# A change to a kernel

A Trainium2 kernel in Tile for eight cores. Each change is traced through the code before it is run; then its result is given, and at the end why.

## The inputs

From the reference program:

~~~python
kernel_name = 'mk_conv_seq_d2_conv_nhwc256_c2f12c'
~~~

The reference program's inputs, by name, type and shape, before any split over the cores:

~~~text
x: bfloat16 [4, 64, 64, 256]
L0_conv_Wf: bfloat16 [256, 32]
L0_conv_bf: bfloat16 [32]
L0_conv_Wg: bfloat16 [256, 32]
L0_conv_bg: bfloat16 [32]
L0_conv_Wh: bfloat16 [256, 128]
L0_conv_bh: bfloat16 [128]
L0_conv_Wo: bfloat16 [128, 256]
L0_conv_bo: bfloat16 [256]
L1_conv_Wq: bfloat16 [256, 256]
L1_conv_Wk: bfloat16 [256, 256]
L1_conv_Wv1: bfloat16 [256, 256]
L1_conv_Wv2: bfloat16 [256, 256]
L1_conv_Wo: bfloat16 [256, 256]
L1_conv_ln_agg_g: bfloat16 [256]
L1_conv_ln_agg_b: bfloat16 [256]
L1_conv_W1: bfloat16 [256, 512]
L1_conv_b1: bfloat16 [512]
L1_conv_W2: bfloat16 [512, 256]
L1_conv_b2: bfloat16 [256]
L1_conv_ln_out_g: bfloat16 [256]
L1_conv_ln_out_b: bfloat16 [256]
~~~

## The kernel

This version passes the check below.

~~~python
import numpy as np
from concourse import bass, mybir
from concourse.libnrt import PhysicalAddress, get_dma_mask_from_physical, logical_to_physical_core_id
from concourse.kernels.custom_comms.operand import DstId, remote_transfer
BF = mybir.dt.bfloat16
F32 = mybir.dt.float32
ALU = mybir.AluOpType
ACTF = mybir.ActivationFunctionType
POOL = mybir.EngineType.Pool
SP = mybir.EngineType.SP
PEE = mybir.EngineType.PE
ACTE = mybir.EngineType.Activation
DVEE = mybir.EngineType.DVE
def input_shard_spec():
    return {"x": (("core_a", "core_b"), None, None, None)}
def _xfer(dst_phys, mask, sem, src, dst):
    pa = PhysicalAddress.from_phys(dst_phys)
    return remote_transfer(
        dst_ids=[DstId(rid=pa.rid, pnc=pa.pnc)], dma_engine_mask=mask, remote_sem=sem.sem, src=src, dst=dst
    )
def _exchange(tc, cc, sem, pairs):
    per = 16 // len(pairs)
    for arm in tc.SwitchCoreId([POOL], n=128):
        me = arm.pa.phys
        free = get_dma_mask_from_physical(me, me ^ 1)
        eng = [e for e in range(16) if free >> e & 1]
        ts = []
        for k, (src, dst) in enumerate(pairs):
            mask = sum(1 << e for e in eng[k * per:(k + 1) * per])
            ts.append(_xfer(me ^ 1, mask, sem, src, dst))
        cc.remote_dma_fused(ts)
    return per * len(pairs)
def _gather_out(tc, cc, sem, src, dst_of_rank, store, acquire):
    for arm in tc.SwitchCoreId([POOL, SP], n=512):
        me = arm.pa.phys
        r = arm.logical % 8
        if r == 0:
            cc.wait_inc(sem, 7 * 8, acquire=acquire)
            store()
            continue
        root = logical_to_physical_core_id(arm.logical - r, arm.node_id_4, trn_type="TRN2")
        free = get_dma_mask_from_physical(me, root)
        eng = [e for e in range(16) if free >> e & 1][:8]
        cc.remote_dma_fused([_xfer(root, sum(1 << e for e in eng), sem, src, dst_of_rank(r))])
def kernel(tc, ins, outs):
    nc = tc.nc
    V, S, G, T = nc.vector, nc.scalar, nc.gpsimd, nc.tensor
    out = outs[0]
    pid = nc.sync.partition_id()
    h = pid % 2
    NP = 8
    stage = [nc.dram_tensor(f"stage{t}", [256, 2, 4, 256], BF) for t in range(NP)]
    from contextlib import ExitStack
    st = ExitStack()
    wp = st.enter_context(tc.sbuf_pool(name="w", bufs=1))
    bigp = st.enter_context(tc.sbuf_pool(name="big", bufs=1))
    sc = ExitStack()
    scp = sc.enter_context(tc.sbuf_pool(name="sc", bufs=1))
    l0 = ExitStack()
    lp = l0.enter_context(tc.sbuf_pool(name="l0", bufs=1, side="right"))
    pp = l0.enter_context(tc.sbuf_pool(name="pp", bufs=4, side="right"))
    xlp = l0.enter_context(tc.sbuf_pool(name="xl", bufs=1, side="right"))
    x = ins["x"]
    xsb = [xlp.tile([128, 16, 256], BF, name=f"xsb{rh}") for rh in range(2)]
    offs = [h * 32, 32 - h * 32]
    for rh in range(2):
        for ch in range(2):
            src = x[0, bass.ds(offs[rh], 32), bass.ds(offs[ch], 32), :].rearrange("(t r) c d -> r c t d", r=2)
            for r in range(2):
                p0 = r * 64 + ch * 32
                nc.sync.dma_start(out=xsb[rh][p0:p0 + 32, :, :], in_=src[r])
    def load(name, shape, src, dt=BF, eng=None):
        t = wp.tile(shape, dt, name=name)
        (eng or nc.gpsimd).dma_start(out=t[:], in_=src)
        return t
    def w3(k):
        return ins[k][:, :].rearrange("(a p) d -> p a d", p=128)
    def col(k):
        return ins[k][:].rearrange("(a p) -> p a", p=128)
    def row(k):
        return ins[k][:].rearrange("(o d) -> o d", o=1)
    identd = nc.inline_tensor(np.eye(128, dtype=np.float32), name="identd")
    identf = load("identf", [128, 128], identd[:, :], dt=F32)
    wf1 = load("wf1", [128, 2, 32], w3("L0_conv_Wf"))
    wg1 = load("wg1", [128, 2, 32], w3("L0_conv_Wg"))
    bfr = load("bfr", [1, 32], row("L0_conv_bf"))
    bgr = load("bgr", [1, 32], row("L0_conv_bg"))
    wh = load("wh", [128, 2, 128], w3("L0_conv_Wh"))
    wo0 = load("wo0", [128, 256], ins["L0_conv_Wo"][:, :])
    bh = load("bh", [128, 1], ins["L0_conv_bh"][:].rearrange("(d o) -> d o", o=1))
    bo = load("bo", [128, 2], col("L0_conv_bo"))
    wq = load("wq", [128, 2, 256], w3("L1_conv_Wq"))
    wk = load("wk", [128, 2, 256], w3("L1_conv_Wk"))
    wv1 = load("wv1", [128, 2, 256], w3("L1_conv_Wv1"))
    wv2 = load("wv2", [128, 2, 256], w3("L1_conv_Wv2"))
    wo1 = load("wo1", [128, 2, 256], w3("L1_conv_Wo"))
    w1 = load("w1", [128, 2, 512], w3("L1_conv_W1"))
    w2 = load("w2", [128, 4, 256], w3("L1_conv_W2"))
    b1 = load("b1", [128, 4], col("L1_conv_b1"))
    g1 = load("g1", [128, 2], col("L1_conv_ln_agg_g"))
    bb1 = load("bb1", [128, 2], col("L1_conv_ln_agg_b"))
    bb1r = load("bb1r", [1, 256], row("L1_conv_ln_agg_b"))
    b2r = load("b2r", [1, 256], row("L1_conv_b2"))
    g2b = load("g2b", [128, 256], row("L1_conv_ln_out_g").to_broadcast([128, 256]))
    b2b = load("b2b", [128, 256], row("L1_conv_ln_out_b").to_broadcast([128, 256]))
    ms = ExitStack()
    ms.enter_context(tc.manual_schedule(engines={PEE, ACTE, DVEE, POOL}))
    ident = wp.tile([128, 128], BF, name="ident")
    V.tensor_copy(ident[:], identf[:])
    wf = wp.tile([128, 2, 4, 32], BF, name="wf")
    wg = wp.tile([128, 2, 4, 32], BF, name="wg")
    V.tensor_copy(wf[:], wf1[:].unsqueeze(2).to_broadcast([128, 2, 4, 32]))
    V.tensor_copy(wg[:], wg1[:].unsqueeze(2).to_broadcast([128, 2, 4, 32]))
    bff = wp.tile([128, 1], F32, name="bff")
    bgf = wp.tile([128, 1], F32, name="bgf")
    ones_row = wp.tile([1, 128], BF, name="ones_row")
    V.memset(ones_row[:], 1.0)
    epst = wp.tile([128, 1], F32, name="epst")
    G.memset(epst[:], 1e-5)
    b1f = wp.tile([128, 4], F32, name="b1f")
    bop = wp.tile([128, 2], F32, name="bop")
    brow = wp.tile([1, 256], BF, name="brow")
    dg1 = wp.tile([128, 2, 256], BF, name="dg1")
    idc = wp.tile([128, 2, 256], BF, name="idc")
    w1g = wp.tile([128, 2, 512], BF, name="w1g")
    wo1c = wp.tile([128, 2, 256], BF, name="wo1c")
    w2c = wp.tile([128, 4, 256], BF, name="w2c")
    def setup_idc():
        V.memset(idc[:], -1.0 / 256.0)
        for a in range(2):
            V.tensor_scalar_add(out=idc[:, a, a * 128:(a + 1) * 128], in0=identf[:], scalar1=-1.0 / 256.0)
    def setup_g():
        for a in range(2):
            V.tensor_scalar_mul(out=dg1[:, a, :], in0=idc[:, a, :], scalar1=g1f[:, a:a + 1])
            V.tensor_scalar_mul(out=w1g[:, a, :], in0=w1[:, a, :], scalar1=g1f[:, a:a + 1])
    def setup_brow():
        V.tensor_copy(g1f[:], g1[:])
        bsum = wp.tile([1, 256], F32, name="bsum")
        V.tensor_add(out=bsum[:], in0=b2r[:], in1=bb1r[:])
        bs1 = wp.tile([1, 1], F32, name="bs1")
        V.reduce_sum(out=bs1[:], in_=bsum[:], axis=mybir.AxisListType.X)
        V.tensor_scalar_mul(out=bs1[:], in0=bs1[:], scalar1=1.0 / 256.0)
        V.tensor_scalar_sub(out=brow[:], in0=bsum[:], scalar1=bs1[:])
    def centre(src, dst, n, sm):
        def f1():
            V.reduce_sum(out=sm[:], in_=src[:], axis=mybir.AxisListType.X)
            V.tensor_scalar_mul(out=sm[:], in0=sm[:], scalar1=1.0 / 256.0)
        def f2():
            for k in range(n):
                V.tensor_scalar_sub(out=dst[:, k, :], in0=src[:, k, :], scalar1=sm[:, k:k + 1])
        return [f1, f2]
    g1f = wp.tile([128, 2], F32, name="g1f")
    sm2 = wp.tile([128, 2], F32, name="sm2")
    sm4 = wp.tile([128, 4], F32, name="sm4")
    setup_parts = [setup_idc, setup_brow, setup_g] + centre(wo1, wo1c, 2, sm2) + centre(w2, w2c, 4, sm4)
    Xo = [scp.tile([128, 2, 8, 64], BF, name=f"Xo{q}") for q in range(4)]
    Xt = [scp.tile([128, 2, 8, 64], BF, name=f"Xt{q}") for q in range(4)]
    Xc = bigp.tile([128, 2, 32, 2, 64], BF, name="Xc")
    Xco = bigp.tile([128, 2, 32, 2, 32], BF, name="Xco")
    qT = scp.tile([128, 2, 32, 64], BF, name="qT")
    kT = scp.tile([128, 2, 64, 64], BF, name="kT")
    Bt = bigp.tile([128, 32, 256], BF, name="Bt")
    cc = st.enter_context(
        tc.collective(
            replica_groups=[list(range(8))],
            shared_outs=[t[:] for t in Xt] + [r[:, :, :, :] for r in stage],
            sems=4 + NP,
        )
    )
    xT = lp.tile([128, 2, 4096], BF, name="xT")
    Fr = lp.tile([128, 4096], BF, name="Fr")
    Gr = lp.tile([128, 2048], BF, name="Gr")
    Vt = lp.tile([128, 32, 130], BF, name="Vt")
    V.memset(Vt[:, :, 128:130], 1.0)
    QB = scp.tile([128, 2, 64, 4, 32], BF, name="QB")
    G.memset(QB[:], 0.0)
    def late_bias():
        ptmp = xtile()
        for a in range(2):
            T.matmul(ptmp[:, a:a + 1], lhsT=wo0[:, a * 128:(a + 1) * 128], rhs=bh[:], start=True, stop=True)
        V.tensor_add(out=bop[:], in0=ptmp[:, 0:2], in1=bo[:])
        ptmp2 = xtile()
        for f in range(4):
            for a in range(2):
                T.matmul(ptmp2[:, f:f + 1], lhsT=w1[:, a, f * 128:(f + 1) * 128], rhs=bb1[:, a:a + 1], start=a == 0, stop=a == 1)
        V.tensor_add(out=b1f[:], in0=ptmp2[:, 0:4], in1=b1[:])
    def unit(u):
        c0 = u * 512
        def tr():
            pt = xtile(BF, 1024)
            for a in range(2):
                for k in range(4):
                    t = u * 4 + k
                    T.transpose(pt[:, a * 512 + k * 128:a * 512 + (k + 1) * 128], xsb[t // 16][:, t % 16, a * 128:(a + 1) * 128], ident[:])
            (S.copy if u == 1 else V.tensor_copy)(xT[:, :, c0:c0 + 512], pt[:].rearrange("p (a c) -> p a c", a=2))
        def fg(w, dst):
            def f():
                pf = xtile()
                for a in range(2):
                    T.matmul(pf[:], lhsT=w[:, a].rearrange("p r d -> p (r d)"), rhs=xT[:, a, c0:c0 + 512], start=a == 0, stop=a == 1)
                if dst is Fr:
                    V.tensor_scalar_add(out=dst[:, c0:c0 + 512], in0=pf[:], scalar1=bff[:])
                else:
                    V.tensor_scalar(out=dst[:, c0:c0 + 512], in0=pf[:], scalar1=bgf[:], scalar2=0.25, op0=ALU.add, op1=ALU.mult)
            return f
        def v():
            pv = xtile()
            for k in range(4):
                d = c0 + k * 128
                for a in range(2):
                    T.matmul(pv[:, k * 128:(k + 1) * 128], lhsT=xT[:, a, d:d + 128], rhs=wh[:, a, :], start=a == 0, stop=a == 1)
            (S.copy if u < 2 else V.tensor_copy)(Vt[:, u * 4:u * 4 + 4, 0:128], pv[:].rearrange("p (k v) -> p k v", k=4))
        gs = [fg(wg, Gr)] if u < 4 else []
        return [tr, fg(wf, Fr)] + gs + [v]
    psX = l0.enter_context(tc.psum_pool(name="psX", bufs=2))
    psS = l0.enter_context(tc.psum_pool(name="psS", bufs=2))
    psO = l0.enter_context(tc.psum_pool(name="psO", bufs=1))
    def xtile(dt=F32, n=512):
        return psX.tile([128, n], dt, name="xb")
    def proj_qk(w, dst, q, g):
        def f():
            pq = xtile()
            for a in range(2):
                T.matmul(pq[:], lhsT=w[:, a, g * 128:(g + 1) * 128], rhs=Xo[q][:, a].rearrange("p r c -> p (r c)"), start=a == 0, stop=a == 1)
            V.tensor_copy(dst[:, g, q * 8:q * 8 + 8, :].rearrange("p r c -> p (r c)"), pq[:])
        return f
    def spread_q(q, g):
        def f():
            for hh in range(4):
                sl = slice(32 * hh, 32 * hh + 32)
                cp = G.tensor_copy
                if q == 3:
                    cp = (S.copy, S.copy, V.tensor_copy, G.tensor_copy)[hh]
                cp(QB[sl, g, :, hh, q * 8:q * 8 + 8], qT[sl, g, q * 8:q * 8 + 8, :].rearrange("p i l -> p l i"))
        return f
    def proj_b(q, m):
        def f():
            pb = xtile()
            for j in range(2):
                for a in range(2):
                    r = m * 4 + j * 2
                    T.matmul(pb[:, j * 256:(j + 1) * 256], lhsT=Xo[q][:, a, r:r + 2, :].rearrange("p r c -> p (r c)"), rhs=wv1[:, a, :], start=a == 0, stop=a == 1)
            r0 = q * 8 + m * 4
            for k in range(2):
                for rep in range(2):
                    (S.copy if q == 3 else V.tensor_copy)(Bt[64 * rep:64 * rep + 64, r0 + k:r0 + k + 3:2, :], pb[64 * k:64 * k + 64, :].rearrange("p (j d) -> p j d", j=2))
        return f
    def proj_k_other(q, g):
        def f():
            pk = xtile()
            r0 = 32 + q * 8
            for a in range(2):
                T.matmul(pk[:], lhsT=wk[:, a, g * 128:(g + 1) * 128], rhs=Xc[:, a, :, :, r0:r0 + 8].rearrange("p j s r -> p r s j"), start=a == 0, stop=a == 1)
            V.tensor_copy(kT[:, g, r0:r0 + 8, :].rearrange("p r c -> p (r c)"), pk[:])
        return f
    def relayout_other(qt):
        for s in range(2):
            for a in range(2):
                V.tensor_copy(Xc[:, a, :, s, 32 + qt * 8:32 + qt * 8 + 8].rearrange("p j r -> p r j"), Xt[qt][:, a, :, (1 - s) * 32:(1 - s) * 32 + 32])
    def relayout_own(dst, q, a, eng):
        eng(dst[:, a, :, :, q * 8:q * 8 + 8].rearrange("p j s r -> p r s j"), Xo[q][:, a].rearrange("p r (s j) -> p r s j", s=2))
    groups = []
    for qt in range(4):
        k = 0
        while k < 32:
            nk = 2
            groups.append((qt, list(range(k, k + nk))))
            k += nk
    stiles = {}
    def emit_S(n):
        qt, gk = groups[n]
        s = psS.tile([128, 2, 512], F32, name="s")
        for i, kt in enumerate(gk):
            T.matmul(s[:, i, :], lhsT=Fr[:, kt * 128:(kt + 1) * 128], rhs=Gr[:, qt * 512:(qt + 1) * 512], start=True, stop=True)
        stiles[n] = s
    ons, onTs = {}, {}
    def normalise_q(qt, o):
        rD = lp.tile([128, 2, 2, 1], F32, name="rD", bufs=2)
        o4 = o[:, :, 0:258].rearrange("p b (c v) -> p b c v", c=2)
        V.reciprocal(rD[:], o4[:, :, :, 128:129])
        on = lp.tile([128, 2, 2, 128], BF, name="on", bufs=2)
        V.tensor_mul(out=on[:], in0=o4[:, :, :, 0:128], in1=rD[:].to_broadcast([128, 2, 2, 128]))
        ons[qt] = on
    def finish_q(qt):
        q0 = qt * 512
        def f1():
            pt = xtile(BF, 512)
            for c in range(4):
                T.transpose(pt[:, c * 128:(c + 1) * 128], ons[qt][:, c // 2, c % 2, :], ident[:])
            onT = lp.tile([128, 512], BF, name="onT", bufs=2)
            V.tensor_copy(onT[:], pt[:])
            onTs[qt] = onT
        def f2(a):
            def f():
                y = xtile()
                T.matmul(y[:], lhsT=wo0[:, a * 128:(a + 1) * 128], rhs=onTs[qt][:], start=True, stop=True)
                V.scalar_tensor_tensor(out=Xo[qt][:, a].rearrange("p r c -> p (r c)"), in0=y[:], scalar=bop[:, a:a + 1], in1=xT[:, a, q0:q0 + 512], op0=ALU.add, op1=ALU.add)
            return f
        def f3():
            n = _exchange(tc, cc, cc.sems[qt], [(Xo[qt][:], Xt[qt][:])])
            cc.wait_inc(cc.sems[qt], n, acquire=[Xt[qt][:]])
            for a in range(2):
                if qt == 3:
                    relayout_own(Xc, qt, a, S.copy)
                else:
                    relayout_own(Xc, qt, a, G.tensor_copy)
                    relayout_own(Xco, qt, a, G.tensor_copy)
        chain = [[f1], [f2(0)], [f2(1), f3]]
        chain += [[proj_qk(wq, qT, qt, g)] for g in range(2)]
        chain += [[proj_qk(wk, kT, qt, g)] for g in range(2)]
        for g in range(2):
            chain[3 + g].append(spread_q(qt, g))
        bs = [proj_b(qt, m) for m in range(2)]
        return chain, bs
    def other_q(qt):
        return [[lambda: relayout_other(qt)]] + [[proj_k_other(qt, g)] for g in range(2)]
    sched = {}
    def at(n, fs):
        sched.setdefault(n, []).extend(fs)
    for u in range(2, 8):
        us = unit(u)
        n0 = (u - 2) * 2
        at(n0, us[:1])
        at(n0 + 1, us[1:])
    at(13, [late_bias])
    for k, f in enumerate(setup_parts):
        at((28, 29, 30, 44, 45, 46, 47)[k], [f])
    for qt in range(3):
        chain, bs = finish_q(qt)
        n0 = 16 * (qt + 1)
        for k, c in enumerate(chain):
            at(n0 + 1 + k, c)
        for k, b in enumerate(bs):
            at(n0 + 9 + k, [b])
        if qt > 0:
            oth = other_q(qt - 1)
            at(n0 + 6, oth[0])
            for k, c in enumerate(oth[1:]):
                at(n0 + 11 + k, c)
    def early_bias():
        pb = xtile()
        for k, r in enumerate((bfr, bgr)):
            rr = wp.tile([1, 4, 32], BF, name=f"brr{k}")
            V.tensor_copy(rr[:], r[:].unsqueeze(1).to_broadcast([1, 4, 32]))
            T.matmul(pb[:, k:k + 1], lhsT=rr[:].rearrange("p a b -> p (a b)"), rhs=ones_row[:, 0:1], start=True, stop=True)
        V.tensor_copy(bff[:], pb[:, 0:1])
        V.tensor_copy(bgf[:], pb[:, 1:2])
    for u in range(2):
        for k, f in enumerate(unit(u)):
            f()
            if u == 0 and k == 0:
                early_bias()
    emit_S(0)
    emit_S(1)
    for n, (qt, gk) in enumerate(groups):
        p = pp.tile([128, 2, 512], BF, name="p")
        S.activation(p[:], stiles.pop(n)[:], ACTF.Exp)
        if n + 2 < len(groups):
            emit_S(n + 2)
        if gk[0] == 0:
            o = psO.tile([128, 2, 512], F32, name="o")
        for i, kt in enumerate(gk):
            for c in range(4):
                T.matmul(o[:, c // 2, (c % 2) * 129:(c % 2) * 129 + 129], lhsT=p[:, i, c * 128:(c + 1) * 128], rhs=Vt[:, kt, 0:129], start=kt == 0 and c % 2 == 0, stop=kt == 31 and c % 2 == 1)
        if gk[-1] == 31:
            normalise_q(qt, o)
        for f in sched.get(n, []):
            f()
    chain, last_b = finish_q(3)
    oth = other_q(2)
    oth[0][0]()
    order = [chain[0], oth[1], chain[1], oth[2], chain[2], chain[3], chain[4], chain[5], chain[6]]
    for c in order:
        for f in c:
            f()
    l0.close()
    mp = st.enter_context(tc.sbuf_pool(name="l1", bufs=1, side="right"))
    yp = st.enter_context(tc.sbuf_pool(name="y", bufs=4, side="right"))
    ps2 = st.enter_context(tc.psum_pool(name="ps2", bufs=2))
    ps1 = st.enter_context(tc.psum_pool(name="ps1", bufs=2))
    psH = st.enter_context(tc.psum_pool(name="psH", bufs=1))
    Ct = mp.tile([128, 32, 256], BF, name="Ct")
    E = mp.tile([128, 2, 2, 64, 32], BF, name="E")
    EBs = [mp.tile([128, 2, 2, 2, 128], BF, name=f"EB{k}") for k in range(3)]
    for eb in EBs:
        G.memset(eb[:], 0.0)
    def one(dt=F32, n=512):
        return ps1.tile([128, n], dt, name="one")
    def proj_b_last(m):
        pb = one()
        for j in range(2):
            for a in range(2):
                r = m * 4 + j * 2
                T.matmul(pb[:, j * 256:(j + 1) * 256], lhsT=Xo[3][:, a, r:r + 2, :].rearrange("p r c -> p (r c)"), rhs=wv1[:, a, :], start=a == 0, stop=a == 1)
        for k in range(2):
            for rep in range(2):
                S.copy(Bt[64 * rep:64 * rep + 64, 24 + m * 4 + k:24 + m * 4 + k + 3:2, :], pb[64 * k:64 * k + 64, :].rearrange("p (j d) -> p j d", j=2))
    def proj_k_last(g):
        pk = one()
        for a in range(2):
            T.matmul(pk[:], lhsT=wk[:, a, g * 128:(g + 1) * 128], rhs=Xc[:, a, :, :, 56:64].rearrange("p j s r -> p r s j"), start=a == 0, stop=a == 1)
        S.copy(kT[:, g, 56:64, :].rearrange("p r c -> p (r c)"), pk[:])
    def proj_c(m, eng):
        pc = one()
        for k in range(2):
            j2 = m * 2 + k
            for a in range(2):
                T.matmul(pc[:, k * 256:(k + 1) * 256], lhsT=Xc[:, a, j2].rearrange("p s l -> p (s l)"), rhs=wv2[:, a, :], start=a == 0, stop=a == 1)
        dst = Ct[:, m * 2:m * 2 + 2, :].rearrange("p i d -> p (i d)")
        if eng == 0:
            V.tensor_copy(dst, pc[:])
        else:
            S.copy(dst, pc[:])
    def scores(g, lb):
        s = ps2.tile([128, 16, 2, 32], F32, name="two")
        for li in range(16):
            l = lb * 16 + li
            T.matmul(s[:, li].rearrange("p s j -> p (s j)"), lhsT=QB[:, g, l].rearrange("p h i -> p (h i)"), rhs=kT[:, g, l, :], start=True, stop=True)
        S.activation(E[:, g, :, lb * 16:lb * 16 + 16, :].rearrange("p s l j -> p l s j"), s[:], ACTF.Exp, scale=float(1.0 / np.sqrt(32.0)))
    ytiles = {}
    pool_pieces = {t: 1 for t in (2, 3, 4, 5, 6, 7, 8, 9, 10, 11, 12, 13)}
    def emit_Y(t, pool=False):
        pcs = [(j2l, ih) for j2l in range(2) for ih in range(2)]
        k = 4 - pool_pieces.get(t, 0)
        for (j2l, ih) in pcs[k:] if pool else pcs[:k]:
            Y = (ypp if pool else yp if t % 3 == 0 else y2p).tile([128, 16, 256], BF, name="Yp" if pool else "Y")
            j2 = t * 2 + j2l
            (G if pool else V).tensor_mul(out=Y[:], in0=Bt[:, ih * 16:ih * 16 + 16, :], in1=Ct[:, j2:j2 + 1, :].to_broadcast([128, 16, 256]))
            ytiles[(t, j2l, ih)] = Y
    Zp = psH.tile([128, 2, 64], F32, name="hbank")
    def zsum(g, lb):
        for li in range(16):
            l = lb * 16 + li
            T.matmul(Zp[:, g], lhsT=ident[:], rhs=E[:, g, :, l, :], start=l == 0, stop=l == 63)
    proj_b_last(0)
    proj_b_last(1)
    relayout_other(3)
    for a in range(2):
        relayout_own(Xco, 3, a, G.tensor_copy)
    scores(0, 0)
    proj_c(0, 0)
    proj_c(1, 0)
    emit_Y(0)
    for g in range(2):
        proj_k_last(g)
    scores(0, 1)
    scores(1, 0)
    scores(1, 1)
    zsum(0, 0)
    zsum(0, 1)
    scores(0, 2)
    scores(0, 3)
    scores(1, 2)
    scores(1, 3)
    for m in range(2, 8):
        proj_c(m, 1)
    for g in range(2):
        for lb in range(2 * (1 - g), 4):
            zsum(g, lb)
    rZ = mp.tile([128, 128], F32, name="rZ")
    V.reciprocal(rZ[:], Zp[:].rearrange("p g j -> p (g j)"))
    rZb = mp.tile([128, 2, 2, 32], BF, name="rZb")
    V.tensor_copy(rZb[:].rearrange("p g s j -> p (g s j)"), rZ[:])
    for m in range(8, 16):
        proj_c(m, 1)
    for g in range(2):
        for s in range(2):
            V.tensor_mul(out=E[:, g, s], in0=E[:, g, s], in1=rZb[:, g, s:s + 1, :].to_broadcast([128, 64, 32]))
    sc.close()
    sp_ = st.enter_context(tc.sbuf_pool(name="sm", bufs=2))
    y2p = st.enter_context(tc.sbuf_pool(name="y2", bufs=5))
    ypp = st.enter_context(tc.sbuf_pool(name="yp", bufs=2))
    eps = 1e-5
    INV = 1.0 / 16.0
    def square(src, ss):
        junk = sp_.tile([128, 256], BF, name="junk")
        S.activation(junk[:], src, ACTF.Square, scale=INV, accum_out=ss)
    def rstd(ss):
        sd = sp_.tile([128, 2], F32, name="sd", bufs=4)
        S.activation(sd[:], ss[:], ACTF.Sqrt, bias=epst[:])
        rs = sp_.tile([128, 2], F32, name="rs", bufs=4)
        V.reciprocal(rs[:], sd[:])
        return rs
    def emit_T(t):
        pt = ps1.tile([128, 2, 2, 128], BF, name="one")
        for j2l in range(2):
            for g in range(2):
                T.transpose(pt[:, j2l, g, :], E[:, g, :, :, t * 2 + j2l].rearrange("p s l -> p (s l)"), ident[:])
        eb = EBs[t % 3]
        for s in range(2):
            ps_ = slice(64 * s, 64 * s + 64)
            S.copy(eb[ps_, :, :, s, :], pt[ps_])
    OTs, hns, hnTs, hss, mss = {}, {}, {}, {}, {}
    hbank = psH.tile([128, 2, 256], F32, name="hbank")
    mbank = psH.tile([128, 2, 256], F32, name="mbank")
    def emit_contr(t):
        PO = ps2.tile([128, 2, 4, 2, 2, 32], F32, name="two")
        eb = EBs[t % 3]
        for j2l in range(2):
            for ih in range(2):
                Y = ytiles.pop((t, j2l, ih))
                for ii in range(16):
                    i = ih * 16 + ii
                    for g in range(2):
                        T.matmul(PO[:, j2l, :, g, :, i].rearrange("p h s -> p s h"), lhsT=Y[:, ii, g * 128:(g + 1) * 128], rhs=eb[:, j2l, g].rearrange("p s (h i) -> p s h i", h=4)[:, :, :, i], start=True, stop=True)
        OT = sp_.tile([128, 2, 2, 64], BF, name="OT")
        for hh in range(4):
            sl = slice(32 * hh, 32 * hh + 32)
            S.copy(OT[sl].rearrange("p g j t -> p j g t"), PO[sl, :, hh].rearrange("p j g s i -> p j g (s i)"))
        OTs[t] = OT
    def emit_Wo(t):
        OT = OTs.pop(t)
        H = hbank[:, t % 2, :]
        for g in range(2):
            T.matmul(H, lhsT=OT[:, g].rearrange("p j t -> p (j t)"), rhs=wo1c[:, g, :], start=g == 0, stop=False)
        for a in range(2):
            T.matmul(H, lhsT=Xco[:, a, t * 2:t * 2 + 2].rearrange("p j s i -> p (j s i)"), rhs=idc[:, a, :], start=False, stop=a == 1)
        if t % 2 == 0:
            hss[t // 2] = sp_.tile([128, 2], F32, name="hss", bufs=4)
        square(H, hss[t // 2][:, t % 2:t % 2 + 1])
    def emit_hn(P):
        rs = rstd(hss.pop(P))
        for k in range(2):
            hn = sp_.tile([128, 256], BF, name="hn", bufs=4)
            S.mul(hn[:], hbank[:, k, :], rs[:, k:k + 1])
            hns[P * 2 + k] = hn
    def emit_hT(t):
        hn = hns.pop(t)
        if t % 2 == 0:
            hnTs[t // 2] = sp_.tile([128, 2, 2, 128], BF, name="hnT", bufs=3)
        hnT = hnTs[t // 2]
        ptr = ps1.tile([128, 2, 128], BF, name="one")
        for a in range(2):
            T.transpose(ptr[:, a, :], hn[:, a * 128:(a + 1) * 128], ident[:])
        S.copy(hnT[:, :, t % 2, :], ptr[:])
    Rs, zs = {}, {}
    def emit_M1(P):
        hnT = hnTs[P]
        R = sp_.tile([128, 4, 256], BF, name="R")
        for fp in range(2):
            m1 = one()
            for k in range(2):
                f = fp * 2 + k
                for a in range(2):
                    T.matmul(m1[:, k * 256:(k + 1) * 256], lhsT=w1g[:, a, f * 128:(f + 1) * 128], rhs=hnT[:, a].rearrange("p a b -> p (a b)"), start=a == 0, stop=a == 1)
            for k in range(2):
                f = fp * 2 + k
                S.activation(R[:, f, :], m1[:, k * 256:(k + 1) * 256], ACTF.Relu, bias=b1f[:, f:f + 1])
        Rs[P] = R
    def emit_M2(t):
        P, k = t // 2, t % 2
        R, hnT = Rs[P], hnTs[P]
        M = mbank[:, t % 2, :]
        for f in range(4):
            T.matmul(M, lhsT=R[:, f, k * 128:(k + 1) * 128], rhs=w2c[:, f, :], start=f == 0, stop=False)
        T.matmul(M, lhsT=ones_row[:], rhs=brow[:], start=False, stop=False)
        for a in range(2):
            T.matmul(M, lhsT=hnT[:, a, k, :], rhs=dg1[:, a, :], start=False, stop=a == 1)
        if k == 0:
            mss[P] = sp_.tile([128, 2], F32, name="mss", bufs=4)
        square(M, mss[P][:, k:k + 1])
    def emit_z(P):
        rs = rstd(mss.pop(P))
        z3 = sp_.tile([128, 2, 256], BF, name="z3", bufs=3)
        z = sp_.tile([128, 2, 256], BF, name="z")
        z2 = z
        for k in range(2):
            S.mul(z[:, k, :], mbank[:, k, :], rs[:, k:k + 1])
        e = V
        e.tensor_mul(out=z2[:], in0=z[:], in1=g2b[:].unsqueeze(1).to_broadcast([128, 2, 256]))
        e.tensor_add(out=z3[:], in0=z2[:], in1=b2b[:].unsqueeze(1).to_broadcast([128, 2, 256]))
        zs[P] = z3
        emit_out(P)
    def emit_out(P):
        z3 = zs.pop(P)
        def store():
            for j2l in range(2):
                for s in range(2):
                    p0 = j2l * 64 + s * 32
                    c0 = P * 4 + j2l + s * 32
                    nc.sync.dma_start(out=out[0, 0:32, c0:c0 + 3:2, :], in_=z3[p0:p0 + 32])
            ov = out[:, :, :, :].rearrange("b (p r) (s j) d -> p b r s j d", p=2, s=2)
            sv = stage[P][:, :, :, :].rearrange("(b p r) s j d -> p b r s (j d)", b=4, p=2)
            nc.sync.dma_start(out=ov[0, 1:4, :, :, P * 4:P * 4 + 4, :].rearrange("b r s j d -> b r s (j d)"), in_=sv[0, 1:4])
            for s in range(2):
                nc.sync.dma_start(out=ov[1, :, :, 1 - s, P * 4:P * 4 + 4, :].rearrange("b r j d -> b r (j d)"), in_=sv[1, :, :, s, :])
        def dst_of_rank(r):
            b, hp = r // 2, r % 2
            v = stage[P][b * 64 + hp * 32:b * 64 + hp * 32 + 32, :, :, :]
            return v.rearrange("i s (t j) d -> j s i t d", t=2)
        _gather_out(tc, cc, cc.sems[4 + P], z3[:], dst_of_rank, store, [stage[P][:, :, :, :]])
    emit_T(0)
    N = 16
    for t in range(N + 5):
        even = t % 2 == 0
        if t + 2 < N:
            emit_Y(t + 2, pool=True)
        if not even and 0 <= t - 3 < N:
            emit_hn((t - 3) // 2)
        if even and 0 <= t - 6 < N:
            emit_z((t - 6) // 2)
        if t + 1 < N:
            emit_Y(t + 1)
            emit_T(t + 1)
        if t < N:
            emit_contr(t)
        if 0 <= t - 1 < N:
            emit_Wo(t - 1)
        if not even and 0 <= t - 3 < N:
            emit_hT(t - 3)
            emit_hT(t - 2)
        if even and 0 <= t - 4 < N:
            emit_M1((t - 4) // 2)
        if not even and 0 <= t - 5 < N:
            emit_M2(t - 5)
            emit_M2(t - 4)
    ms.close()
    st.close()
~~~

## The check

Each version is built for the chip and then run in the instruction-level simulator with its race detector on. The run must end, and the outputs must be finite and agree with the reference within bounds. A version can fail by a data race, a semaphore race, a deadlock, NaN or inf, wrong values, a read of memory that it has not written, or a refusal by the build. The simulator fills memory that was never written with NaN and refuses most reads of bytes that still belong to an earlier tile. Tile gives a tile its slot at its first write; tiles of one tag take their slots in the order in which the code first writes them, while other ready work may be reordered; a deadlock over slots is found when the kernel is built.

## Change 1, to the kernel above

~~~diff
--- before.py
+++ after.py
@@ -46,8 +46,7 @@
     nc = tc.nc
     V, S, G, T = nc.vector, nc.scalar, nc.gpsimd, nc.tensor
     out = outs[0]
-    pid = nc.sync.partition_id()
-    h = pid % 2
+    hs = [nc.sync.partition_id() % 2, nc.scalar.partition_id() % 2]
     NP = 8
     stage = [nc.dram_tensor(f"stage{t}", [256, 2, 4, 256], BF) for t in range(NP)]
     from contextlib import ExitStack
@@ -62,13 +61,16 @@
     xlp = l0.enter_context(tc.sbuf_pool(name="xl", bufs=1, side="right"))
     x = ins["x"]
     xsb = [xlp.tile([128, 16, 256], BF, name=f"xsb{rh}") for rh in range(2)]
-    offs = [h * 32, 32 - h * 32]
-    for rh in range(2):
+    def load_x(rh, t0, t1):
         for ch in range(2):
-            src = x[0, bass.ds(offs[rh], 32), bass.ds(offs[ch], 32), :].rearrange("(t r) c d -> r c t d", r=2)
+            eng, h = ((nc.sync, hs[0]), (nc.scalar, hs[1]))[ch]
+            o = (h * 32, 32 - h * 32)
+            src = x[0, bass.ds(o[rh], 32), bass.ds(o[ch], 32), :].rearrange("(t r) c d -> r c t d", r=2)
             for r in range(2):
                 p0 = r * 64 + ch * 32
-                nc.sync.dma_start(out=xsb[rh][p0:p0 + 32, :, :], in_=src[r])
+                eng.dma_start(out=xsb[rh][p0:p0 + 32, t0:t1, :], in_=src[r][:, t0:t1, :])
+    load_x(0, 0, 16)
+    load_x(1, 0, 16)
     def load(name, shape, src, dt=BF, eng=None):
         t = wp.tile(shape, dt, name=name)
         (eng or nc.gpsimd).dma_start(out=t[:], in_=src)
@@ -113,6 +115,7 @@
     V.tensor_copy(wg[:], wg1[:].unsqueeze(2).to_broadcast([128, 2, 4, 32]))
     bff = wp.tile([128, 1], F32, name="bff")
     bgf = wp.tile([128, 1], F32, name="bgf")
+    bgq = wp.tile([128, 1], F32, name="bgq")
     ones_row = wp.tile([1, 128], BF, name="ones_row")
     V.memset(ones_row[:], 1.0)
     epst = wp.tile([128, 1], F32, name="epst")
@@ -192,13 +195,20 @@
                 for k in range(4):
                     t = u * 4 + k
                     T.transpose(pt[:, a * 512 + k * 128:a * 512 + (k + 1) * 128], xsb[t // 16][:, t % 16, a * 128:(a + 1) * 128], ident[:])
-            (S.copy if u == 1 else V.tensor_copy)(xT[:, :, c0:c0 + 512], pt[:].rearrange("p (a c) -> p a c", a=2))
+            pv = pt[:].rearrange("p (a c) -> p a c", a=2)
+            if u < 2:
+                V.tensor_copy(xT[:, 0, c0:c0 + 512], pv[:, 0])
+                S.copy(xT[:, 1, c0:c0 + 512], pv[:, 1])
+            else:
+                V.tensor_copy(xT[:, :, c0:c0 + 512], pv)
         def fg(w, dst):
             def f():
                 pf = xtile()
                 for a in range(2):
                     T.matmul(pf[:], lhsT=w[:, a].rearrange("p r d -> p (r d)"), rhs=xT[:, a, c0:c0 + 512], start=a == 0, stop=a == 1)
-                if dst is Fr:
+                if u < 2 and dst is Gr:
+                    S.activation(dst[:, c0:c0 + 512], pf[:], ACTF.Identity, bias=bgq[:], scale=0.25)
+                elif dst is Fr:
                     V.tensor_scalar_add(out=dst[:, c0:c0 + 512], in0=pf[:], scalar1=bff[:])
                 else:
                     V.tensor_scalar(out=dst[:, c0:c0 + 512], in0=pf[:], scalar1=bgf[:], scalar2=0.25, op0=ALU.add, op1=ALU.mult)
@@ -345,13 +355,17 @@
             T.matmul(pb[:, k:k + 1], lhsT=rr[:].rearrange("p a b -> p (a b)"), rhs=ones_row[:, 0:1], start=True, stop=True)
         V.tensor_copy(bff[:], pb[:, 0:1])
         V.tensor_copy(bgf[:], pb[:, 1:2])
-    for u in range(2):
-        for k, f in enumerate(unit(u)):
-            f()
-            if u == 0 and k == 0:
-                early_bias()
+        V.tensor_scalar_mul(out=bgq[:], in0=bgf[:], scalar1=0.25)
+    u0, u1 = unit(0), unit(1)
+    u0[0]()
+    early_bias()
+    u0[1]()
+    u0[2]()
     emit_S(0)
     emit_S(1)
+    for f in (u1[0], u0[3], u1[1], u1[2]):
+        f()
+    sched[0].insert(0, u1[3])
     for n, (qt, gk) in enumerate(groups):
         p = pp.tile([128, 2, 512], BF, name="p")
         S.activation(p[:], stiles.pop(n)[:], ACTF.Exp)
@@ -591,28 +605,28 @@
         _gather_out(tc, cc, cc.sems[4 + P], z3[:], dst_of_rank, store, [stage[P][:, :, :, :]])
     emit_T(0)
     N = 16
-    for t in range(N + 5):
+    for t in range(N + 4):
         even = t % 2 == 0
         if t + 2 < N:
             emit_Y(t + 2, pool=True)
-        if not even and 0 <= t - 3 < N:
-            emit_hn((t - 3) // 2)
-        if even and 0 <= t - 6 < N:
-            emit_z((t - 6) // 2)
+        if not even and 0 <= t - 5 < N:
+            emit_z((t - 5) // 2)
         if t + 1 < N:
             emit_Y(t + 1)
             emit_T(t + 1)
-        if t < N:
-            emit_contr(t)
+        if not even and 0 <= t - 3 < N:
+            emit_hn((t - 3) // 2)
         if 0 <= t - 1 < N:
             emit_Wo(t - 1)
         if not even and 0 <= t - 3 < N:
             emit_hT(t - 3)
             emit_hT(t - 2)
         if even and 0 <= t - 4 < N:
-            emit_M1((t - 4) // 2)
-        if not even and 0 <= t - 5 < N:
-            emit_M2(t - 5)
             emit_M2(t - 4)
+            emit_M2(t - 3)
+        if t < N:
+            emit_contr(t)
+        if not even and 0 <= t - 3 < N:
+            emit_M1((t - 3) // 2)
     ms.close()
     st.close()
~~~

### Trace

1. The diff, in order.
 - Input load: `hs` holds a partition id per issuing engine. `load_x` puts ch=0 on sync and ch=1 on scalar, same `xsb` rows, t 0..16.
 - `bgq` [128,1] F32 is added in `wp`.
 - `tr()` for u<2: the copy to `xT` is split, half on vector and half on scalar.
 - `fg` for u<2, Gr: `S.activation(... Identity, bias=bgq[:], scale=0.25)`.
 - Prologue: unit 0 and unit 1 parts are interleaved with `emit_S(0)`, `emit_S(1)`; `u1[3]` moves to `sched[0]`.
 - Last loop: N+4 trips; `emit_z` at odd t with t-5; `emit_hn` now after `emit_Y(t + 1)`/`emit_T(t + 1)`; `emit_Wo`, `emit_hT` and `emit_M2` now before `emit_contr(t)`; `emit_M1` after it at odd t. Touches hbank, mbank, tags "one", "Y", "hn", "hnT", "R", "z3".

2. Load. Is every row of `xsb` still written? `p0 = r * 64 + ch * 32` gives 0, 32, 64, 96, each 32 rows and 16 t. `o[rh]` and `o[ch]` repeat the old `offs`, with h read on the engine that issues. These are plain copies from SP and ACT, both of which the Trainium skill's DMA page names as hardware-generated queues. Full coverage, same bytes.

3. `bgq`. Who writes it before its read? `early_bias()` ends with `V.tensor_scalar_mul(out=bgq[:], in0=bgf[:], scalar1=0.25)`, and it runs before `u0[2]()`, the first Gr part. Value: 0.25·pf + 0.25·b equals the vector form (pf + b)·0.25. ScalarE reads PSUM and writes SBUF bf16, which is legal.

4. `tr()` split. `pt` is [128,1024] bf16, 2 KiB, one bank, and two engines read disjoint columns of it. The Trainium skill's PSUM page says ScalarE and VectorE reading one bank at the same time collide even at disjoint columns. Both copies read the same Tile tile, and Tile's bank tracker serialises same-bank pairs of two engines within a tensor. `xT[:, 0]` and `xT[:, 1]` together cover the old write. Closed by that tracker.

5. Prologue data. `emit_S(0)` and `emit_S(1)` read Fr columns 0..511 and Gr 0..511, both from `u0[1]`, `u0[2]`. `emit_S(2)` at n=0 reads Fr 512..767, from `u1[1]`, already run. The n=0 PV matmuls read Vt 0 and 1, from `u0[3]`, run. Vt 4 and 5 are read at n=2; `u1[3]` runs at the end of n=0. `sched[0]` exists because `at(0, us[:1])` made it for u=2. Gr 512..1023 is read for qt=1, later. Complete.

6. Last loop, trips by count. hn/hT/M1 of P at t=2P+3 (3..17); M2(2P), M2(2P+1) at t=2P+4 (4..18); z(P) at t=2P+5 (5..19). N+4=20 trips reach t=19, so all eight P are covered. hbank: Wo(0) at t=1, Wo(1) at t=2, hn(0) at t=3 before Wo(2) in the same trip. mbank: M2(0,1) at t=4, z(0) at t=5, M2(2,3) at t=6. R and hnT are written before they are read. Values are right if the loop runs.

7. Slot waits against engine order. `tc.manual_schedule(engines={PEE, ACTE, DVEE, POOL})` is open over this whole loop, so those four queues keep written order. Does any instruction wait for a slot that a later-written instruction frees? `emit_Y(t + 1)` is written before `emit_contr(t)`, so "Y" is the place. y2p has 5 slots and serves t%3 != 0; yp has 4 and serves t%3 == 0. Vector writes `4 - pool_pieces` pieces: 4 for t=0, 1, 14, 15, and 3 for t=2..13.

8. Counting y2p.
 - Y(1): 4, then Y(2) at trip 1: 3, making 7 over 5. Two pieces wait for contr(1). At t=1 there is no hn, and Wo(0) needs nothing later on vector. It proceeds.
 - Y(4) at trip 3: contr(1) and contr(2) are earlier in PE order, so all 5 slots come free without contr(3). hn(0) in trip 3 follows freely.
 - Y(5) at trip 4: 3+3=6 over 5, so the third piece waits for contr(4). At even t, PE ahead of contr(4) has T(5), Wo(3), M2(0), M2(1); none needs a vector instruction written after Y(5). It proceeds.
 - Y(6) at trip 5 is in yp: Y(3) had 3 pieces, freed by contr(3). It proceeds.
 - Y(7) at trip 6: Y(4) and Y(5) are freed by contr(4), contr(5), so 3 slots are taken, 2 left.
 - Y(8) at trip 7: 3 pieces, 2 free. The third waits for a Y(7) tile, and only `emit_contr(7)` reads and releases those.

9. Trip 7 followed further. It is odd with t-3=4, so `emit_hn(2)` runs, now written after `emit_Y(8)`. Its `rstd` holds `V.reciprocal(rs[:], sd[:])` on vector, behind the blocked third piece of Y(8). `S.mul(hn[:], hbank[:, k, :], rs[:, k:k + 1])` waits for that reciprocal. `emit_hT(4)` transposes `hn` on TensorE and waits for the mul. Wo(6) also writes hbank[0], which `emit_hn(2)` must read first. `emit_contr(7)` is written after both Wo(6) and hT on TensorE.
 So: vector Y(8) third piece → contr(7) → TensorE Wo(6) and hT(4) → scalar mul → vector reciprocal → behind Y(8). The ring is closed.

10. Could the TensorE array's own reordering break it? The Trainium skill's TensorE page says only LDWEIGHTS is pulled ahead and matmuls stay in program order, so contr(7)'s matmuls cannot pass. In the old order hn(2) came before Y(8), and contr(7) before Wo(6) and hT(4), so no ring formed there.

11. Other waits. Yp has 2 slots: Yp(t+2) waits for contr(t) on the Pool queue, and nothing ahead of contr(t) on TensorE needs a later Pool instruction, so that alone adds no ring. z(P) comes before Y(t+1) on vector, so its reciprocal and multiplies are not trapped.

12. Weighing. Input load, bias and prologue close; loop counts and bank reuse close. The ring at t=7 depends only on written order and 5 slots against 6 tiles, so it holds on every schedule that keeps the manual order, and it should be met when the kernel is built. The forecast is a deadlock over the "Y" slots.

Verdict before the run: it deadlocks (chance of passing: 5 in 100).

### Result

The version deadlocked.

~~~text
concourse.bass_interp.DeadlockException: Deadlock detected!
Tile Yp_4734 (needed by I-4735, InstTensorTensor from kernel.py::442) is waiting for a slot of tag 'Yp' (without tag= or offset=, a tile's tag is its name) of pool 'yp' (bufs=2); all of that tag's slots are held by Yp_3401, Yp_4560.
Tile Y_5711 (needed by I-5712, InstTensorTensor from kernel.py::442) is waiting for a slot of tag 'Y' (without tag= or offset=, a tile's tag is its name) of pool 'y2' (bufs=5); all of that tag's slots are held by Y_4562, Y_4564, Y_4566, Y_5707, Y_5709.
If the tiles on a line above must be live at the same time, raise bufs= for their tag or give some of them another tag.
Core 0, ins I-4746, BassTileSwitchBlock from kernel.py::34 deadlocked waiting for instruction I-4735, InstTensorTensor from kernel.py::442 to start in instruction I-4746
Core 0, ins I-5723, InstReciprocal from kernel.py::496 deadlocked waiting for instruction I-5712, InstTensorTensor from kernel.py::442 to start in instruction I-5723
Core 0, ins I-5725, InstActivation from kernel.py::539 deadlocked waiting for instruction I-5723, InstReciprocal from kernel.py::496 to complete in instruction I-5725
Core 0, ins I-5727, InstActivation from kernel.py::539 deadlocked waiting for instruction I-5723, InstReciprocal from kernel.py::496 to complete in instruction I-5727
Core 0, ins I-5727, InstActivation from kernel.py::539 deadlocked waiting for instruction I-5725, InstActivation from kernel.py::539 to start in instruction I-5727
Core 0, ins I-5728, InstMatmult from kernel.py::529 deadlocked waiting for instruction I-5725, InstActivation from kernel.py::539 to complete in instruction I-5728
Core 0, ins I-5728, InstMatmult from kernel.py::529 deadlocked waiting for instruction I-5727, InstActivation from kernel.py::539 to complete in instruction I-5728
Core 0, ins I-5729, InstMatmult from kernel.py::529 deadlocked waiting for instruction I-5728, InstMatmult from kernel.py::529 to start in instruction I-5729
[cut]
~~~

## Trying a fix

Step 9 found it. `Y_5711` is the third piece of Y(8), while `Y_4562`, `Y_4564` and `Y_4566` are Y(7); I-5723 is the trapped reciprocal of `emit_hn(2)`. `Yp_4734` waits for contr(7) too. The tail is cut. The reciprocal must precede `emit_Y(t + 1)`.

~~~diff
--- before.py
+++ after.py
@@ -612,9 +612,9 @@
         if not even and 0 <= t - 5 < N:
             emit_z((t - 5) // 2)
+        if not even and 0 <= t - 3 < N:
+            emit_hn((t - 3) // 2)
         if t + 1 < N:
             emit_Y(t + 1)
             emit_T(t + 1)
-        if not even and 0 <= t - 3 < N:
-            emit_hn((t - 3) // 2)
         if 0 <= t - 1 < N:
             emit_Wo(t - 1)
~~~

Both halves of `hbank` come from earlier trips, so `emit_hn` can finish before Y(8). Wo(6), hT(4) and contr(7) then proceed and free the slots of Y(7) and Yp(7). At even trips nothing ahead of contr(t) on TensorE needs vector work behind Y(t+1). No tile or slot is added, and hn still reads `hbank` before the next Wo. The remaining risk is a fault that the deadlock hid in the split input load or the prologue; it looks small. Chance of passing: 90 in 100.

The patched version passed the check.

The run confirms that the order cures the deadlock and exposes no second fault; the patched version was not run on a chip. It gives up the later place of `emit_hn`, one part of the change, and keeps the rest. "The reciprocal must precede `emit_Y(t + 1)`" is too strong: writing `emit_contr(t)` ahead of `emit_Wo(t - 1)` and `emit_hT` also breaks the ring, though it gives up more and was not run.

## Why change 1 failed

The rule comes from the line `tc.manual_schedule(engines={PEE, ACTE, DVEE, POOL})`: each of these queues keeps its written order, so a write that waits for a slot holds everything written behind it. Before the change two orders protected these lines: `emit_hn` stood ahead of `emit_Y(t + 1)`, and `emit_contr(t)` stood ahead of `emit_Wo(t - 1)` and `emit_hT`. Either alone keeps this ring open.

On a chip. The build stops while the instructions are being ordered, so no program exists and nothing reaches a chip.

The trace in hindsight. The forecast was right. Step 9 decided it, with step 8's count of "3 pieces, 2 free" at trip 7. The failing run leaves steps 2 to 6 untested by itself, but the patched version keeps those lines and passes. Step 11 found that the Yp wait "alone adds no ring", which fits its place in the message as a follower. The runs showed no other fault. The trace rested on no left-out lines.

To carry over. When a reorder under a manual schedule moves an instruction past a tile's first write on the same queue, or puts other work ahead of the instruction that releases the tile's slot, count the tag's live tiles each trip. Then check whether the releasing instruction, or anything written ahead of it on its own queue, waits directly or through other queues for something written later on the blocked queue.
